# A change to a kernel

A Trainium2 kernel in raw Bass. Each change is traced through the code before it is run; then its result is given, and at the end why.

## The inputs

From the reference program:

~~~python
kernel_name = 'mk_prb_d2_jaxref_r8_40acb0'
~~~

The reference program's inputs, by name, type and shape:

~~~text
L0_attn_x: float32 [4, 512, 128]
L0_attn_W_disp: float32 [128, 256]
L0_attn_W_val: float32 [128, 128]
L0_attn_rel_pos_emb: float32 [64, 16]
L0_attn_W_strain: float32 [16, 16]
L0_attn_W_pos: float32 [16, 16]
L0_attn_W_bond: float32 [16, 1]
L0_attn_W_dmg: float32 [16, 16]
L0_attn_b_dmg: float32 [16]
L0_attn_W_dmg_out: float32 [16, 1]
L0_attn_b_dmg_out: float32 [1]
L0_attn_W_cproj: float32 [128, 128]
L0_ffn_scale: float32 [128]
L0_ffn_gate_w: float32 [16, 128]
L0_ffn_gate_b: float32 [16]
L0_ffn_mlp1_w: float32 [16, 256, 128]
L0_ffn_mlp1_b: float32 [16, 256]
L0_ffn_mlp2_w: float32 [16, 128, 128]
L0_ffn_mlp2_b: float32 [16, 128]
L1_attn_w_qkv: float32 [128, 384]
L1_attn_w_out: float32 [128, 128]
L1_ffn_rw1: float32 [128, 512]
L1_ffn_rb1: float32 [512]
L1_ffn_rw2: float32 [512, 8]
L1_ffn_rb2: float32 [8]
L1_ffn_W1: float32 [8, 128, 512]
L1_ffn_b1: float32 [8, 512]
L1_ffn_W2: float32 [8, 512, 128]
L1_ffn_b2: float32 [8, 128]
~~~

## The kernel

This version passes the check below. Parts that the changes do not touch are left out, as marked.

~~~python
from contextlib import ExitStack
import concourse.bass as bass
from concourse import mybir
F32 = mybir.dt.float32
F32R = mybir.dt.float32r
ALU = mybir.AluOpType
ACT = mybir.ActivationFunctionType
AX = mybir.AxisListType
P = 128
B, T, C = 4, 512, 128
NT = T // P
TT = B * NT
H0, BD, HS = 16, 16, 8
WIN = 64
G = 2
HG = H0 // G
PAD = WIN - 1
TP = PAD + T + 1
JQ = WIN // 4
E0, K0, I0 = 16, 4, 128
LIMIT, ALPHA = 7.0, 1.702
H1, HD = 16, 8
HQ = 4
E1, K1, FF = 8, 2, 512
FQ = FF // P
EPS = 1e-5
MASKED = -3.0e38
RING = 4
SCALE1 = float(C) ** -0.5
class Count:
    def __init__(self, sem):
        self.sem, self.n = sem, 0
    def inc(self, instruction, by=1):
        instruction.then_inc(self.sem, by)
        self.n += by
        return self.n
def chain_of(engine, count):
    def link(instruction):
        engine.wait_ge(count.sem, count.inc(instruction))
    return link
def dram_rows(tensor, offset, dims):
    return bass.AP(tensor=tensor.tensor, offset=tensor.offset + offset, ap=dims)
def build(nc, t_in, out):
    ctx = ExitStack()
    with ctx:
        def sb(name, shape, dt=F32, where=ctx):
            return where.enter_context(nc.sbuf_tensor(name, shape, dt))
        def psum(name, shape, where=ctx):
            return where.enter_context(nc.psum_tensor(name, shape, F32))
        def sem(name):
            return ctx.enter_context(nc.semaphore(name))
        ident = sb("ident", [P, P])
        ACC = sb("ACC", [P, TT, C])
# ... lines 54 to 64 left out
        last = v.max(m8[:, t, :], scores[:, t, :])
# ... lines 66 to 89 left out
def first_layer(nc, t_in, l0, sb, psum, sem, ident, ACC, nhalf, stats, mv, rstd):
# ... lines 91 to 93 left out
    tT = sb("tT", [P, B, T], F32, l0)
    w1T = sb("w1T", [P, E0, I0], F32, l0)
    w2T = sb("w2T", [P, E0, C], F32, l0)
    b1T = sb("b1T", [P, E0], F32, l0)
    route = sb("route", [P, TT, E0], F32, l0)
    wad = sb("wad", [P, G, 2, P], F32, l0)
    PT = sb("PT", [P, WIN], F32, l0)
    lred = sb("lred", [P, 2, 4, 32], F32, l0)
    mz = sb("mz", [P, JQ, WIN], F32, l0)
    bdmg = sb("bdmg", [P, 1], F32, l0)
    bdo = sb("bdo", [P, 1], F32, l0)
    wval = sb("wval", [P, C], F32, l0)
    wcp = sb("wcp", [P, G, C], F32, l0)
    lones = sb("lones", [P, 4, 32], F32, l0)
    AD = sb("AD", [P, 2, B, TP], F32, l0)
    attT = sb("attT", [P, G, 2, T], F32, l0)
    vp = sb("vp", [P, 8, HG, 32], F32, l0)
    Z = sb("Z", [P, JQ, T], F32, l0)
    d_x = [sem(f"d_x{b}") for b in range(B)]
    d_attn_w, d_gate_w, d_mlp_w, d_band0 = sem("d_attn_w"), sem("d_gate_w"), sem("d_mlp_w"), sem("d_band0")
    band = nc.dram_tensor("band", [2, 2, 32, 64, P], F32, kind="Internal").ap()
    with ExitStack() as su:
        X = sb("X", [P, TT, C], F32, su)
        XN = sb("XN", [P, TT, C], F32, su)
        TF = sb("TF", [P, TT, C], F32, su)
# ... lines 119 to 135 left out
        ones8 = sb("ones8", [P, HG], F32, su)
        mt = sb("mt", [WIN, WIN], F32, su)
        mt2 = sb("mt2", [WIN, JQ, 32, 4], F32, su)
        zero = sb("zero", [P, 2048], F32, su)
        ss = sb("ss", [P, TT], F32, su)
        r2 = sb("r2", [P, TT], F32, su)
        gsc = sb("gsc", [P, TT, E0], F32, su)
# ... lines 143 to 149 left out
        S = [psum(f"su{i}", [P, 512], su) for i in range(8)]
        block = su.enter_context(nc.Block())
# ... lines 152 to 161 left out
        def _(sp):
            for b in range(B):
                sp.dma_start(X[:, NT * b:NT * b + NT, :], x[:, NT * b:NT * b + NT, :]).then_inc(d_x[b], 16)
            wd = t_in["L0_attn_W_disp"]
            with nc.allow_non_contiguous_dma(reason="small weights"):
                sp.dma_start(wdisp[:], wd.rearrange("k (g n) -> k g n", g=G)).then_inc(d_attn_w, 16)
                for s, n in enumerate(("L0_attn_W_strain", "L0_attn_W_dmg")):
                    sp.dma_start(wrep[:, s, :], dram_rows(t_in[n], 0, [[0, HG], [BD, BD], [1, BD]])).then_inc(d_attn_w, 16)
                for s, n in enumerate(("L0_attn_W_bond", "L0_attn_W_dmg_out")):
                    sp.dma_start(wcol[:, s:s + 1], dram_rows(t_in[n], 0, [[0, HG], [1, BD], [1, 1]])).then_inc(d_attn_w, 16)
                sp.dma_start(bdmg[:], dram_rows(t_in["L0_attn_b_dmg"], 0, [[0, HG], [1, BD], [1, 1]])).then_inc(d_attn_w, 16)
                sp.dma_start(bdo[:], dram_rows(t_in["L0_attn_b_dmg_out"], 0, [[0, P], [1, 1]])).then_inc(d_attn_w, 16)
                sp.dma_start(rel[:], t_in["L0_attn_rel_pos_emb"]).then_inc(d_attn_w, 16)
                sp.dma_start(wpos[:], dram_rows(t_in["L0_attn_W_pos"], 0, [[BD, BD], [0, HG], [1, BD]])).then_inc(d_attn_w, 16)
                sp.dma_start(wval[:], t_in["L0_attn_W_val"]).then_inc(d_attn_w, 16)
                for half in range(2):
                    sp.dma_start(wcp[64 * half:64 * half + 64, :, :],
                                 t_in["L0_attn_W_cproj"].rearrange("(g r) n -> r g n", g=G)).then_inc(d_attn_w, 16)
                sp.dma_start(gw[:], t_in["L0_ffn_gate_w"]).then_inc(d_gate_w, 16)
                sp.dma_start(gb[:], dram_rows(t_in["L0_ffn_gate_b"], 0, [[0, P], [1, E0]])).then_inc(d_gate_w, 16)
                sp.dma_start(scl[:], dram_rows(t_in["L0_ffn_scale"], 0, [[1, P], [1, 1]])).then_inc(d_gate_w, 16)
                sp.dma_start(w1r[:], dram_rows(t_in["L0_ffn_mlp1_w"], 0, [[2 * C, I0], [2 * I0 * C, E0], [1, C]])).then_inc(d_mlp_w, 16)
                sp.dma_start(w2r[:], t_in["L0_ffn_mlp2_w"].rearrange("e h i -> h e i")).then_inc(d_mlp_w, 16)
                sp.dma_start(b1r[:], t_in["L0_ffn_mlp1_b"]).then_inc(d_mlp_w, 16)
                sp.dma_start(b2r[:], t_in["L0_ffn_mlp2_b"]).then_inc(d_mlp_w, 16)
            sp.wait_ge(zero_ready, 1)
            flat = band.rearrange("a k n r s -> (a k n r s)").rearrange("(p f) -> p f", p=P)
            for i in range(4):
                sp.dma_start(flat[:, 2048 * i:2048 * i + 2048], zero[:]).then_inc(d_band0, 16)
            sp.wait_ge(d_band0, 64)
        @block.gpsimd
        def _(pool):
            link = chain_of(pool, s_pool)
            link(pool.memset(ident[:], 0.0))
            pool.affine_select(out=ident[:], in_=ident[:], compare_op=ALU.not_equal, fill=1.0, base=0,
                               pattern=[[-1, P]], channel_multiplier=1).then_inc(const_ready, 1)
            pool.memset(nhalf[:], -0.5)
            link(pool.memset(ones8[:], 1.0))
            link(pool.affine_select(out=mask8[:], in_=ones8[:], compare_op=ALU.is_ge, fill=0.0, base=0,
                                    pattern=[[-BD, HG]], channel_multiplier=1))
            pool.affine_select(out=mask8[:], in_=mask8[:], compare_op=ALU.is_ge, fill=0.0, base=BD - 1,
                               pattern=[[BD, HG]], channel_multiplier=-1).then_inc(const_ready, 1)
            link(pool.memset(zero[:], 0.0))
            link(pool.affine_select(out=mt[:], in_=zero[0:WIN, 0:WIN], compare_op=ALU.is_ge, fill=MASKED,
                                    base=-PAD, pattern=[[1, WIN]], channel_multiplier=1))
            pool.tensor_copy(mt2[:], mt[:].rearrange("t (q j) -> t q j", j=4).unsqueeze(2).to_broadcast([WIN, JQ, 32, 4])
                             ).then_inc(mt_ready, 1)
            pool.memset(lones[:], 0.0)
            link(pool.memset(vp[:], 0.0))
            for hh in range(4):
                last = pool.memset(lones[:, hh, 8 * hh:8 * hh + 8], 1.0)
            link(last)
            pool.memset(AD[:, :, :, 0:PAD], 0.0)
            pool.memset(AD[:, :, :, PAD + T:TP], 0.0)
            pool.memset(xnT[:, :, 0:PAD], 0.0)
            pool.memset(xnT[:, :, PAD + T:TP], 0.0).then_inc(zero_ready, 1)
            pool.wait_ge(mv_ready, 1)
            link(pool.tensor_scalar(rstd[:], mv[:, :, 1], EPS, 1.0, ALU.add, ALU.mult))
            pool.tensor_tensor(rstd[:], rstd[:], nhalf[:], ALU.pow).then_inc(rstd_ready, 1)
            pool.wait_ge(ss_ready, 1)
            link(pool.tensor_scalar(r2[:], ss[:], 1.0 / C, EPS, ALU.mult, ALU.add))
            pool.tensor_tensor(r2[:], r2[:], nhalf[:], ALU.pow).then_inc(r2_ready, 1)
        @block.vector
        def _(v):
# ... lines 226 to 240 left out
            for s in range(2):
                for a in range(4):
                    last = v.tensor_scalar(lred[:, s, a, a:32:4], mask8[:], wcol[:, s:s + 1], None, ALU.mult)
            v.tensor_scalar(bdo[:], bdo[:], 0.5, None, ALU.mult).then_inc(blk_ready, 1)
            v.wait_ge(rstd_ready, 1)
            for t in range(TT):
                last = v.tensor_scalar(XN[:, t, :], X[:, t, :], mv[:, t, 0:1], rstd[:, t:t + 1], ALU.subtract, ALU.mult)
# ... lines 248 to 278 left out
        def _(act):
            for b in range(B):
                act.wait_ge(xnT_pe, b + 1)
                act.copy(xnT[:, b, PAD:PAD + T], S[2 + b][:, :]).then_inc(xnT_sb, 1)
            act.wait_ge(wt_pe, 1)
            act.copy(wdispT[:], S[6][:, 0:G * P]).then_inc(wt_sb, 1)
            act.wait_ge(wad_pe, 1)
            act.copy(wad[:], S[7][:]).then_inc(wad_sb, 1)
            act.wait_ge(d_gate_w, 48)
            for b in range(B):
                act.wait_ge(tT_pe, b + 1)
                act.activation(tT[:, b, :], S[2 + b][:, :], ACT.Copy, scale=scl[:, 0:1]).then_inc(tT_sb, 1)
            act.wait_ge(exp_ready, 1)
            act.activation(route[:], route[:], ACT.Exp).then_inc(exp_done, 1)
            for i in range(8):
                act.wait_ge(mlp_pe, i + 1)
                dst, e = (w1T, 4 * i) if i < 4 else (w2T, 4 * i - 16)
                act.activation(dst[:, e:e + 4, :].rearrange("p e c -> p (e c)"), S[6 + i % 2][:, :], ACT.Copy,
                               scale=1.0 if i < 4 else (LIMIT + 1.0) / 2).then_inc(mlp_sb, 1)
            for i in range(4):
                act.wait_ge(mzt_pe, i + 1)
                act.copy(mz[:, 4 * i:4 * i + 4, :].rearrange("p q t -> p (q t)"), S[4 + i % 2][:, 0:256]).then_inc(mzt_sb, 1)
# ... lines 301 to 368 left out
    items_reduced, banks_free = sem("items_reduced"), sem("banks_free")
    strain_ready, gelu_done, th_ready = sem("strain_ready"), sem("gelu_done"), sem("th_ready")
    w1_staged, h_ready, xg_ready, sig_ready, s_ready, y_ready, y_used = (
        sem(n) for n in ("w1_staged", "h_ready", "xg_ready", "sig_ready", "s_ready", "y_ready", "y_used"))
    ad_pe, ad_sb = sem("ad_pe"), sem("ad_sb")
    zm_ready, zt_ready, mx_ready, zs_ready, ex_ready = (sem(n) for n in ("zm_ready", "zt_ready", "mx_ready", "zs_ready", "ex_ready"))
    d_out = [sem("d_skew0"), sem("d_skew1")]
    d_in = [sem("d_band_in0"), sem("d_band_in1")]
    band_pe, band_act, band_dve, vw_pe, vw_sb, nd_pe, rc_ready, att_ready = (
        sem(n) for n in ("band_pe", "band_act", "band_dve", "vw_pe", "vw_sb", "nd_pe", "rc_ready", "att_ready"))
    cp_pe = sem("cp_pe")
    for g in range(G):
        with ExitStack() as lp:
            ring = sb(f"ring{g}", [P, RING, 2, B, T], F32, lp)
            xg = sb(f"xg{g}", [P, 2, T], F32, lp)
            t2 = sb(f"t2{g}", [P, 2, T], F32, lp)
            w1s = sb(f"w1s{g}", [P, I0], F32, lp)
            LG = psum(f"LG{g}", [P, 2, 2, T], lp)
            PH = psum(f"PH{g}", [P, 2, T], lp)
            PY = psum(f"PY{g}", [P, 2, 4, C], lp)
            block = lp.enter_context(nc.Block())
            N0 = g * WIN
            Q0 = g * JQ
            U0 = g * 32
            @block.gpsimd
            def _(pool):
                if g == 0:
                    pool.sem_inc(items_reduced, RING)
                    pool.sem_inc(banks_free, 2)
                    pool.sem_inc(y_used, 2)
                    pool.sem_inc(xg_ready, 1)
                def stage(it):
                    pool.tensor_copy(w1s[:], w1T[:, bass.ds(HG * g + it, 1), :]).then_inc(w1_staged, 1)
                stage(0)
                with pool.Fori(0, 7) as it:
                    pool.wait_ge(h_ready, U0 + 4 * it + 4)
                    stage(it + 1)
            @block.vector
            def _(v):
                for i in range(4):
                    v.wait_ge(ad_pe, 8 * g + 2 * i + 2)
                    v.tensor_copy(AD[:, i // 2, 2 * (i % 2) + 1, PAD:PAD + T], LG[:, i % 2, 1, :]).then_inc(ad_sb, 1)
                v.wait_ge(ad_sb, 8 * g + 8)
                def item(n, j):
                    slot = n % RING
                    v.wait_ge(items_reduced, N0 + j + 1)
                    for s, extra in ((0, PT[:, bass.ds(j, 1)]), (1, bdmg[:, 0:1])):
                        v.scalar_tensor_tensor(out=ring[:, slot, s, :, :], in0=AD[:, s, :, bass.ds(j, T)], scalar=extra,
                                               in1=AD[:, s, :, PAD:PAD + T], op0=ALU.add, op1=ALU.subtract
                                               ).then_inc(strain_ready, 1)
                def logits(par, q):
                    v.wait_ge(th_ready, Q0 + q + 1)
                    zq = Z[:, bass.ds(q, 1), :].rearrange("p o t -> p (o t)")
                    v.scalar_tensor_tensor(out=zq, in0=zq, scalar=-5.0, in1=LG[:, par, 0, :], op0=ALU.mult, op1=ALU.add
                                           ).then_inc(banks_free, 1)
                def glu_in(c, it, u):
                    v.wait_ge(h_ready, u + 1)
                    v.tensor_scalar(xg[:, c % 2, :], PH[:, c % 2, :], b1T[:, bass.ds(HG * g + it, 1)], LIMIT,
                                    ALU.add, ALU.min).then_inc(xg_ready, 1)
                def glu_out(c, u):
                    v.wait_ge(sig_ready, u + 1)
                    v.scalar_tensor_tensor(out=xg[:, c % 2, :], in0=t2[:, c % 2, :], scalar=1.0, in1=xg[:, c % 2, :],
                                           op0=ALU.add, op1=ALU.mult).then_inc(s_ready, 1)
                def combine(c, it, u):
                    v.wait_ge(y_ready, u + 1)
                    for i in range(4):
                        a = ACC[:, 4 * c + i, :]
                        ins = v.scalar_tensor_tensor(out=a, in0=PY[:, c % 2, i, :], scalar=route[:, 4 * c + i, bass.ds(HG * g + it, 1)],
                                                     in1=a, op0=ALU.mult, op1=ALU.add)
                    ins.then_inc(y_used, 1)
                def body(it, last=False):
                    j, u = 8 * it, U0 + 4 * it
                    glu_in(0, it, u)
                    item(2, j + 2)
                    glu_out(0, u)
                    item(3, j + 3)
                    glu_in(1, it, u + 1)
                    item(4, j + 4)
                    combine(0, it, u)
                    glu_out(1, u + 1)
                    item(5, j + 5)
                    logits(0, 2 * it)
                    glu_in(2, it, u + 2)
                    item(6, j + 6)
                    combine(1, it, u + 1)
                    glu_out(2, u + 2)
                    glu_in(3, it, u + 3)
                    item(7, j + 7)
                    combine(2, it, u + 2)
                    glu_out(3, u + 3)
                    if not last:
                        item(0, j + 8)
                        item(1, j + 9)
                    combine(3, it, u + 3)
                    logits(1, 2 * it + 1)
                item(0, 0)
                item(1, 1)
                with v.Fori(0, 7) as it:
                    body(it)
                body(7, True)
            @block.scalar
            def _(act):
                for i in range(4):
                    act.wait_ge(ad_pe, 8 * g + 2 * i + 1)
                    act.copy(AD[:, i // 2, 2 * (i % 2), PAD:PAD + T], LG[:, i % 2, 0, :]).then_inc(ad_sb, 1)
                def gelu(n, j):
                    slot = n % RING
                    act.wait_ge(strain_ready, 2 * (N0 + j) + 2)
                    act.activation(ring[:, slot], ring[:, slot], ACT.Gelu).then_inc(gelu_done, 1)
                def tanh(par, q):
                    act.wait_ge(items_reduced, RING + N0 + 4 * q + 4)
                    act.activation(Z[:, bass.ds(q, 1), :].rearrange("p o t -> p (o t)"), LG[:, par, 1, :], ACT.Tanh, bias=bdo[:, 0:1], scale=0.5).then_inc(th_ready, 1)
                def sig(c, u):
                    act.wait_ge(xg_ready, u + 2)
                    act.activation(t2[:, c % 2, :], xg[:, c % 2, :], ACT.Tanh, scale=ALPHA / 2).then_inc(sig_ready, 1)
                def body(it, last=False):
                    j, u = 8 * it, U0 + 4 * it
                    sig(0, u)
                    gelu(1, j + 1)
                    gelu(2, j + 2)
                    sig(1, u + 1)
                    gelu(3, j + 3)
                    gelu(4, j + 4)
                    tanh(0, 2 * it)
                    gelu(5, j + 5)
                    sig(2, u + 2)
                    gelu(6, j + 6)
                    sig(3, u + 3)
                    gelu(7, j + 7)
                    if not last:
                        gelu(0, j + 8)
                    tanh(1, 2 * it + 1)
                gelu(0, 0)
                with act.Fori(0, 7) as it:
                    body(it)
                body(7, True)
            @block.tensor
            def _(pe):
                for i in range(8):
                    s, b = i // 4, i % 4
                    bank = LG[:, (i // 2) % 2, i % 2, :]
                    if i >= 4:
                        pe.wait_ge(ad_sb, 8 * g + 4)
                    pe.matmul(bank, wad[:, g, s, :], xnT[:, b, PAD:PAD + T], start=True, stop=True).then_inc(ad_pe, 1)
                pe.wait_ge(ad_sb, 8 * g + 8)
                def reduce(n, j, q):
                    slot, par = n % RING, (n // 4) % 2
                    if n % 4 == 0:
                        pe.wait_ge(banks_free, Q0 + q + 1)
                    pe.wait_ge(gelu_done, N0 + j + 1)
                    for s in range(2):
                        for b in range(B):
                            mm = pe.matmul(LG[32 * b:32 * b + 32, par, s, :], lred[:, s, n % 4, :], ring[:, slot, s, b, :],
                                           start=(n % 4 == 0), stop=(n % 4 == 3))
                    mm.then_inc(items_reduced, 1)
                def hidden(c, u, staged):
                    pe.wait_ge(w1_staged, staged)
                    pe.wait_ge(xg_ready, u)
                    pe.matmul(PH[:, c % 2, :], w1s[:], tT[:, c, :], start=True, stop=True).then_inc(h_ready, 1)
                def expert_out(c, it, u):
                    pe.wait_ge(s_ready, u + 1)
                    pe.wait_ge(y_used, u + 1)
                    for i in range(4):
                        mm = pe.matmul(PY[:, c % 2, i, :], xg[:, c % 2, P * i:P * i + P], w2T[:, bass.ds(HG * g + it, 1), :].rearrange("p o c -> p (o c)"),
                                       start=True, stop=True)
                    mm.then_inc(y_ready, 1)
                def body(it, last=False):
                    j, u, w = 8 * it, U0 + 4 * it, HG * g + it + 1
                    reduce(0, j, 2 * it)
                    hidden(1, u + 1, w)
                    expert_out(0, it, u)
                    reduce(1, j + 1, 2 * it)
                    reduce(2, j + 2, 2 * it)
                    hidden(2, u + 2, w)
                    expert_out(1, it, u + 1)
                    reduce(3, j + 3, 2 * it)
                    hidden(3, u + 3, w)
                    reduce(4, j + 4, 2 * it + 1)
                    expert_out(2, it, u + 2)
                    reduce(5, j + 5, 2 * it + 1)
                    if not last:
                        hidden(0, u + 4, w + 1)
                    reduce(6, j + 6, 2 * it + 1)
                    expert_out(3, it, u + 3)
                    reduce(7, j + 7, 2 * it + 1)
                hidden(0, U0, HG * g + 1)
                with pe.Fori(0, 7) as it:
                    body(it)
                body(7, True)
        with ExitStack() as sm:
            zs = sb(f"zs{g}", [P, 2, 32, JQ, 4], F32, sm)
            wide = sb(f"wide{g}", [P, 2, 32, P], F32, sm)
            wtT = sb(f"wtT{g}", [P, 32, P], F32, sm)
            mx = sb(f"mx{g}", [P, 2, 32], F32, sm)
            rc = sb(f"rc{g}", [P, 2, P], F32, sm)
            ZT = psum(f"ZT{g}", [P, JQ, P], sm)
            W = [psum(f"W{g}{i}", [P, 4, P], sm) for i in range(4)]
# ... lines 566 to 570 left out
                    weigh(ti)
                    gather(ti - 1)
                gather(NT - 1)
            @block.sync
            def _(sp):
                for ti in range(NT):
                    m, par = M0 + ti, ti % 2
                    sp.wait_ge(ex_ready, m + 1)
                    for k in range(2):
                        dst = dram_rows(band, (par * 2 + k) * 32 * 64 * P, [[P + 1, 64], [64 * P, 32], [1, WIN]])
                        sp.dma_start(dst, zs[64 * k:64 * k + 64, par].rearrange("r n q j -> r n (q j)")).then_inc(d_out[par], 16)
                    sp.wait_ge(d_out[par], 32 * (m // 2 + 1))
                    if ti >= 2:
                        sp.wait_ge(band_pe, 8 * (m - 1))
                    for k in range(2):
                        sp.dma_start(wide[64 * k:64 * k + 64, par], band[par, k].rearrange("n r s -> r n s")).then_inc(d_in[par], 16)
            @block.vector
            def _(v):
                zh = Z[:, :, 0:WIN]
                v.tensor_tensor(zh, zh, mz[:], ALU.add).then_inc(zm_ready, 1)
                def weigh(ti):
                    m, par = M0 + ti, ti % 2
                    v.wait_ge(zt_ready, m + 1)
                    zt = ZT[:].rearrange("p q (n j) -> p n q j", j=4)
                    v.tensor_reduce(mx[:, par], zt, AX.XY, ALU.max).then_inc(mx_ready, 1)
                    v.wait_ge(mx_ready, m + 1)
                    if ti >= 2:
                        v.wait_ge(d_out[par], 32 * (m // 2))
                    v.tensor_tensor(zs[:, par], zt, mx[:, par].unsqueeze(2).unsqueeze(3).to_broadcast([P, 32, JQ, 4]),
                                    ALU.subtract).then_inc(zs_ready, 1)
                def gather(ti):
                    m = M0 + ti
                    for i in range(1, 8, 2):
                        v.wait_ge(band_pe, 8 * m + i + 1)
                        v.tensor_copy(wtT[:, 4 * i:4 * i + 4, :], W[i % 2][:]).then_inc(band_dve, 1)
                    v.wait_ge(nd_pe, m + 1)
                    v.reciprocal(rc[:], W[3][:, 0:2, :]).then_inc(rc_ready, 1)
                    v.wait_ge(rc_ready, m + 1)
                    v.tensor_tensor(attT[:, g, :, P * ti:P * ti + P], W[3][:, 2:4, :], rc[:], ALU.mult).then_inc(att_ready, 1)
                steps(weigh, gather)
            @block.scalar
            def _(act):
                def weigh(ti):
                    m, par = M0 + ti, ti % 2
                    act.wait_ge(zs_ready, m + 1)
                    act.activation(zs[:, par], zs[:, par], ACT.Exp).then_inc(ex_ready, 1)
                def gather(ti):
                    m = M0 + ti
                    act.wait_ge(vw_pe, m + 1)
                    act.wait_ge(nd_pe, m)
                    for hh in range(4):
                        ins = act.copy(vp[:, :, hh:HG:4, 8 * hh:8 * hh + 8],
                                       W[2][:].rearrange("p a c -> p (a c)").rearrange("p (n h e) -> p n h e", n=8, e=HS)[:, :, hh:HG:4, :])
                    ins.then_inc(vw_sb, 1)
                    for i in range(0, 8, 2):
                        act.wait_ge(band_pe, 8 * m + i + 1)
                        act.copy(wtT[:, 4 * i:4 * i + 4, :], W[i % 2][:]).then_inc(band_act, 1)
                steps(weigh, gather)
            @block.tensor
            def _(pe):
                def weigh(ti):
                    m = M0 + ti
                    pe.wait_ge(zs_ready, m)
                    for q in range(JQ):
                        mm = pe.transpose(ZT[:, q, :], Z[:, q, P * ti:P * ti + P], ident[:])
                    mm.then_inc(zt_ready, 1)
# ... lines 637 to 673 left out
    with ExitStack() as cp:
        O = [psum(f"O{i}", [P, 4, C], cp) for i in range(4)]
        block = cp.enter_context(nc.Block())
        @block.tensor
        def _(pe):
            for b in range(B):
                r = 64 * (b % 2)
                for i in range(NT):
                    for g in range(G):
                        mm = pe.matmul(O[b][:, i, :], attT[r:r + 64, g, b // 2, P * i:P * i + P], wcp[r:r + 64, g, :],
                                       start=(g == 0), stop=(g == G - 1))
                mm.then_inc(cp_pe, 1)
        @block.vector
        def _(v):
            for b in range(B):
                v.wait_ge(cp_pe, b + 1)
                a = ACC[:, NT * b:NT * b + NT, :]
                v.tensor_tensor(a, a, O[b][:], ALU.add)
def second_layer(nc, t_in, out, l1, sb, psum, sem, ident, ACC, nhalf, stats, mv, rstd):
# ... lines 693 to 712 left out
    with ExitStack() as su:
        wqkv = sb("wqkv", [P, 3, C], F32, su)
        XN = sb("XN2", [P, TT, C], F32, su)
# ... lines 716 to 718 left out
        HR = sb("HR", [P, FQ, B, T], F32, su)
# ... lines 720 to 727 left out
        S = [psum(f"sv{i}", [P, 512], su) for i in range(8)]
        block = su.enter_context(nc.Block())
# ... lines 730 to 736 left out
        def _(sp):
            with nc.allow_non_contiguous_dma(reason="small weights"):
                sp.dma_start(wqkv[:], t_in["L1_attn_w_qkv"].rearrange("k (s n) -> k s n", s=3)).then_inc(d_w[0], 16)
                sp.dma_start(wv[:], t_in["L1_attn_w_qkv"][:, 2 * C:3 * C]).then_inc(d_w[0], 16)
                sp.dma_start(rw1[:], t_in["L1_ffn_rw1"]).then_inc(d_w[0], 16)
                sp.dma_start(rb1r[:], t_in["L1_ffn_rb1"].rearrange("(a p) -> a p", p=P)).then_inc(d_w[0], 16)
                sp.dma_start(rw2[:], t_in["L1_ffn_rw2"].rearrange("(a p) e -> p a e", p=P)).then_inc(d_w[0], 16)
                sp.dma_start(rb2[:], dram_rows(t_in["L1_ffn_rb2"], 0, [[0, P], [1, E1]])).then_inc(d_w[0], 16)
                sp.dma_start(b1r[:], t_in["L1_ffn_b1"].rearrange("e (a p) -> (e a) p", p=P)).then_inc(d_w[0], 16)
                sp.dma_start(b2r1[:], t_in["L1_ffn_b2"]).then_inc(d_w[0], 16)
                sp.dma_start(W1[:], t_in["L1_ffn_W1"].rearrange("e k f -> k e f")).then_inc(d_w[1], 16)
                sp.dma_start(W2[:], t_in["L1_ffn_W2"].rearrange("e (a p) c -> p e a c", p=P)).then_inc(d_w[1], 16)
                sp.wait_ge(w_zero, 1)
                wout = t_in["L1_attn_w_out"].rearrange("(q h e) n -> h e q n", q=HQ, e=HD)
                for hh in range(4):
                    sp.dma_start(wo[32 * hh:32 * hh + HD, :, :], wout[hh]).then_inc(d_w[2], 16)
            sp.wait_ge(d_w[1], 32)
            sp.wait_ge(d_w[2], 64)
# ... lines 755 to 789 left out
        def _(v):
            link = chain_of(v, s_dve)
            for t in range(TT):
                last = v.bn_stats(stats[:, t, :], ACC[:, t, :])
            link(last)
            for t in range(TT):
                last = v.bn_aggr(mv[:, t, :], stats[:, t, :])
            last.then_inc(mv_ready, 1)
            v.wait_ge(rstd_ready, 1)
            for t in range(TT):
                last = v.tensor_scalar(XN[:, t, :], ACC[:, t, :], mv[:, t, 0:1], rstd[:, t:t + 1], ALU.subtract, ALU.mult)
            last.then_inc(xn_ready, 1)
            v.wait_ge(b_pe, 1)
            v.tensor_copy(b1c[:].rearrange("p e a -> p (e a)"), S[0][:, 0:E1 * FQ])
            v.tensor_copy(rb1c[:], S[0][:, 64:64 + FQ]).then_inc(b_sb, 1)
            v.wait_ge(sc_pe, 1)
            v.wait_ge(w_ready, 1)
            link(v.tensor_tensor(sc[:], S[1][:, 0:TT * E1].rearrange("p (t e) -> p t e", e=E1),
                                 rb2[:].unsqueeze(1).to_broadcast([P, TT, E1]), ALU.add))
            top_k_route(v, link, sc, gate, m8, gt, eq, c0, c1, small, E1, K1, exp_ready, exp_done).then_inc(gate_ready, 1)
            for i in range(4):
                v.wait_ge(gt_pe, i + 1)
                v.tensor_copy(gateT[:, 4 * i:4 * i + 4, :].rearrange("e t p -> e (t p)"), S[2 + i % 2][0:E1, :]).then_inc(gt_sb, 1)
            for i in range(4):
                v.wait_ge(b2_pe, i + 1)
                a = ACC[:, 4 * i:4 * i + 4, :].rearrange("p t c -> p (t c)")
                v.tensor_tensor(a, a, S[2 + i % 2][:, :], ALU.add).then_inc(b2_sb, 1)
        @block.scalar
        def _(act):
            for b in range(B):
                act.wait_ge(xT_pe, b + 1)
                act.copy(xT[:, b, :], S[2 + b][:, :]).then_inc(xT_sb, 1)
            act.wait_ge(b_sb, 1)
            for i in range(16):
                a, b = i % 4, i // 4
                act.wait_ge(hr_pe, i + 1)
                act.activation(HR[:, a, b, :], S[2 + i % 6][:, :], ACT.Relu, bias=rb1c[:, a:a + 1]).then_inc(hr_sb, 1)
            act.wait_ge(exp_ready, 1)
            act.activation(gate[:], gate[:], ACT.Exp).then_inc(exp_done, 1)
# ... lines 829 to 864 left out
    KS = sb("KS", [P, HQ, T], F32R, l1)
    QS = sb("QS", [P, HQ, T], F32R, l1)
    hi = sb("hi", [P, 2, 2, T], F32, l1)
    XB = sb("XB", [P, T], F32, l1)
    VA = sb("VA", [P, NT, H1, 32], F32, l1)
    MX = sb("MX", [P, NT, HQ, 4], F32, l1)
    NX = sb("NX", [P, NT, HQ, 4, 32], F32, l1)
    EX = sb("EX", [P, 2, 4, NT, T], F32, l1)
    ND = sb("ND", [P, 2, T], F32, l1)
    RC = sb("RC", [P, T], F32, l1)
    AT = sb("AT", [P, HQ, T], F32, l1)
    HB = sb("HB", [P, 2, FQ, T], F32, l1)
    SS = psum("SS", [P, 2, 2, T], l1)
    PHh = psum("PHh", [P, 2, T], l1)
    PYy = psum("PYy", [P, 4, C], l1)
    PN = psum("PN", [P, T], l1)
    block = l1.enter_context(nc.Block())
# ... lines 882 to 887 left out
    USES = len(tasks)
# ... lines 889 to 894 left out
    h_ready, h_relu, y_ready, y_used, d_done = (sem(n) for n in ("h_ready1", "h_relu", "y_ready1", "y_used1", "d_done"))
    UH, UE = E1 * FQ, E1
    def slot_of(name):
        return use[name] % 2
    def is_filled(b, name):
        return USES * b + use[name] + 1
    def may_fill(b, name):
        return (USES // 2) * b + use[name] // 2 + 1
    def is_emptied(b, name):
        return may_fill(b, name) + 1
# ... lines 905 to 908 left out
    def pieces(first, end):
        return [(*blocks[n // 4], n % 4) for n in range(first, end)]
    def after_scores(h):
        return 12 + 3 * h // 2, 12 + 3 * (h + 1) // 2
    @block.sync
    def _(sp):
        with sp.Fori(0, B) as b:
            sp.wait_ge(freed[slot_of("o")], is_emptied(b, "o"))
            sp.dma_start(outd[:, bass.ds(NT * b, NT), :], ACC[:, bass.ds(NT * b, NT), :]).then_inc(d_done, 16)
        sp.wait_ge(d_done, 16 * B)
    @block.gpsimd
    def _(pool):
        pool.sem_inc(freed[0], 1)
        pool.sem_inc(freed[1], 1)
        pool.sem_inc(h_relu, 2)
        pool.sem_inc(y_ready, 2)
        pool.sem_inc(y_used, 1)
        pool.sem_inc(nd_copied, 1)
        pool.sem_inc(at_ready, 2)
        pool.memset(NX[:], 0.0)
        pool.memset(VA[:], 0.0).then_inc(ms_ready, 1)
        pool.wait_ge(ms_ready, 1)
        pool.memset(VA[:, :, :, HD:HD + 1], 1.0).then_inc(ms_ready, 1)
    @block.tensor
    def _(pe):
        def fill(b, name):
            pe.wait_ge(freed[slot_of(name)], may_fill(b, name))
            return SS[:, slot_of(name), :, :]
# ... lines 937 to 1138 left out
_OUT = ((B, T, C), "float32")
def kernel(**inputs):
# ... lines 1141 to 1145 left out
    for name in inputs:
        a = np.ascontiguousarray(inputs[name])
        arrays[f"in_{name}"] = a
        handles[name] = nc.dram_tensor(f"in_{name}", a.shape, mybir.dt.from_np(a.dtype), kind="ExternalInput").ap()
    out = nc.dram_tensor("out", _OUT[0], F32, kind="ExternalOutput").ap()
# ... lines 1151 to 1153 left out
~~~

## The check

Each version is built for the chip and then run in the instruction-level simulator with its race detector on. The run must end, and the outputs must be finite and agree with the reference within bounds. A version can fail by a data race, a semaphore race, a deadlock, NaN or inf, wrong values, a read of memory that it has not written, or a refusal by the build. The simulator fills memory that was never written with NaN and refuses most reads of bytes that still belong to an earlier tile.

## Change 1, to the kernel above

~~~diff
--- before.py
+++ after.py
@@ -26,6 +26,8 @@
 EPS = 1e-5
 MASKED = -3.0e38
 RING = 4
+PE_ITEMS = (1, 4, 6)
+NPE = len(PE_ITEMS)
 SCALE1 = float(C) ** -0.5
 class Count:
     def __init__(self, sem):
@@ -105,9 +107,10 @@
     wval = sb("wval", [P, C], F32, l0)
     wcp = sb("wcp", [P, G, C], F32, l0)
     lones = sb("lones", [P, 4, 32], F32, l0)
+    DHL = sb("DHL", [P, 2, B, TP], F32R, l0)
+    eyes = sb("eyes", [P, 2, P], F32R, l0)
     AD = sb("AD", [P, 2, B, TP], F32, l0)
     attT = sb("attT", [P, G, 2, T], F32, l0)
-    vp = sb("vp", [P, 8, HG, 32], F32, l0)
     Z = sb("Z", [P, JQ, T], F32, l0)
     d_x = [sem(f"d_x{b}") for b in range(B)]
     d_attn_w, d_gate_w, d_mlp_w, d_band0 = sem("d_attn_w"), sem("d_gate_w"), sem("d_mlp_w"), sem("d_band0")
@@ -136,7 +139,6 @@
         ones8 = sb("ones8", [P, HG], F32, su)
         mt = sb("mt", [WIN, WIN], F32, su)
         mt2 = sb("mt2", [WIN, JQ, 32, 4], F32, su)
-        zero = sb("zero", [P, 2048], F32, su)
         ss = sb("ss", [P, TT], F32, su)
         r2 = sb("r2", [P, TT], F32, su)
         gsc = sb("gsc", [P, TT, E0], F32, su)
@@ -187,7 +189,7 @@
             sp.wait_ge(zero_ready, 1)
             flat = band.rearrange("a k n r s -> (a k n r s)").rearrange("(p f) -> p f", p=P)
             for i in range(4):
-                sp.dma_start(flat[:, 2048 * i:2048 * i + 2048], zero[:]).then_inc(d_band0, 16)
+                sp.dma_start(flat[:, 2048 * i:2048 * i + 2048], Z[:, 0:4, :].rearrange("p q t -> p (q t)")).then_inc(d_band0, 16)
             sp.wait_ge(d_band0, 64)
         @block.gpsimd
         def _(pool):
@@ -201,13 +203,12 @@
                                     pattern=[[-BD, HG]], channel_multiplier=1))
             pool.affine_select(out=mask8[:], in_=mask8[:], compare_op=ALU.is_ge, fill=0.0, base=BD - 1,
                                pattern=[[BD, HG]], channel_multiplier=-1).then_inc(const_ready, 1)
-            link(pool.memset(zero[:], 0.0))
-            link(pool.affine_select(out=mt[:], in_=zero[0:WIN, 0:WIN], compare_op=ALU.is_ge, fill=MASKED,
+            link(pool.memset(Z[:, 0:4, :], 0.0))
+            link(pool.affine_select(out=mt[:], in_=Z[0:WIN, 0, 0:WIN], compare_op=ALU.is_ge, fill=MASKED,
                                     base=-PAD, pattern=[[1, WIN]], channel_multiplier=1))
             pool.tensor_copy(mt2[:], mt[:].rearrange("t (q j) -> t q j", j=4).unsqueeze(2).to_broadcast([WIN, JQ, 32, 4])
                              ).then_inc(mt_ready, 1)
-            pool.memset(lones[:], 0.0)
-            link(pool.memset(vp[:], 0.0))
+            link(pool.memset(lones[:], 0.0))
             for hh in range(4):
                 last = pool.memset(lones[:, hh, 8 * hh:8 * hh + 8], 1.0)
             link(last)
@@ -241,6 +242,8 @@
             for s in range(2):
                 for a in range(4):
                     last = v.tensor_scalar(lred[:, s, a, a:32:4], mask8[:], wcol[:, s:s + 1], None, ALU.mult)
+            v.tensor_copy(eyes[:, 0, :], ident[:])
+            v.tensor_scalar(eyes[:, 1, :], ident[:], -1.0, None, ALU.mult)
             v.tensor_scalar(bdo[:], bdo[:], 0.5, None, ALU.mult).then_inc(blk_ready, 1)
             v.wait_ge(rstd_ready, 1)
             for t in range(TT):
@@ -370,13 +373,14 @@
     strain_ready, gelu_done, th_ready = sem("strain_ready"), sem("gelu_done"), sem("th_ready")
     w1_staged, h_ready, xg_ready, sig_ready, s_ready, y_ready, y_used = (
         sem(n) for n in ("w1_staged", "h_ready", "xg_ready", "sig_ready", "s_ready", "y_ready", "y_used"))
-    ad_pe, ad_sb = sem("ad_pe"), sem("ad_sb")
+    ad_pe, ad_sb, dh_ready, dl_ready = sem("ad_pe"), sem("ad_sb"), sem("dh_ready"), sem("dl_ready")
+    sd_ready, sd_taken = sem("sd_ready"), sem("sd_taken")
     zm_ready, zt_ready, mx_ready, zs_ready, ex_ready = (sem(n) for n in ("zm_ready", "zt_ready", "mx_ready", "zs_ready", "ex_ready"))
     d_out = [sem("d_skew0"), sem("d_skew1")]
     d_in = [sem("d_band_in0"), sem("d_band_in1")]
     band_pe, band_act, band_dve, vw_pe, vw_sb, nd_pe, rc_ready, att_ready = (
         sem(n) for n in ("band_pe", "band_act", "band_dve", "vw_pe", "vw_sb", "nd_pe", "rc_ready", "att_ready"))
-    cp_pe = sem("cp_pe")
+    vp_zero, cp_pe = sem("vp_zero"), sem("cp_pe")
     for g in range(G):
         with ExitStack() as lp:
             ring = sb(f"ring{g}", [P, RING, 2, B, T], F32, lp)
@@ -384,22 +388,32 @@
             t2 = sb(f"t2{g}", [P, 2, T], F32, lp)
             w1s = sb(f"w1s{g}", [P, I0], F32, lp)
             LG = psum(f"LG{g}", [P, 2, 2, T], lp)
-            PH = psum(f"PH{g}", [P, 2, T], lp)
-            PY = psum(f"PY{g}", [P, 2, 4, C], lp)
+            SD = psum(f"SD{g}", [P, 2, T], lp)
+            PH = psum(f"PH{g}", [P, T], lp)
+            PY = psum(f"PY{g}", [P, 4, C], lp)
             block = lp.enter_context(nc.Block())
             N0 = g * WIN
             Q0 = g * JQ
             U0 = g * 32
+            D0 = g * 8
+            def runs(engine, body):
+                with engine.Fori(0, 3) as it:
+                    body(it, 32, 32)
+                body(3, 32, 0)
+                with engine.Fori(4, 7) as it:
+                    body(it, 0, 0)
+                body(7, 0, None)
             @block.gpsimd
             def _(pool):
                 if g == 0:
                     pool.sem_inc(items_reduced, RING)
                     pool.sem_inc(banks_free, 2)
-                    pool.sem_inc(y_used, 2)
+                    pool.sem_inc(y_used, 1)
                     pool.sem_inc(xg_ready, 1)
                 def stage(it):
                     pool.tensor_copy(w1s[:], w1T[:, bass.ds(HG * g + it, 1), :]).then_inc(w1_staged, 1)
                 stage(0)
+                pool.memset(Z[:, 0:8, 0:32], 0.0)
                 with pool.Fori(0, 7) as it:
                     pool.wait_ge(h_ready, U0 + 4 * it + 4)
                     stage(it + 1)
@@ -409,21 +423,23 @@
                     v.wait_ge(ad_pe, 8 * g + 2 * i + 2)
                     v.tensor_copy(AD[:, i // 2, 2 * (i % 2) + 1, PAD:PAD + T], LG[:, i % 2, 1, :]).then_inc(ad_sb, 1)
                 v.wait_ge(ad_sb, 8 * g + 8)
-                def item(n, j):
+                def item(n, j, t0):
                     slot = n % RING
                     v.wait_ge(items_reduced, N0 + j + 1)
                     for s, extra in ((0, PT[:, bass.ds(j, 1)]), (1, bdmg[:, 0:1])):
-                        v.scalar_tensor_tensor(out=ring[:, slot, s, :, :], in0=AD[:, s, :, bass.ds(j, T)], scalar=extra,
-                                               in1=AD[:, s, :, PAD:PAD + T], op0=ALU.add, op1=ALU.subtract
-                                               ).then_inc(strain_ready, 1)
-                def logits(par, q):
+                        if s == 0 or n not in PE_ITEMS:
+                            ins = v.scalar_tensor_tensor(out=ring[:, slot, s, :, t0:T], in0=AD[:, s, :, bass.ds(j + t0, T - t0)],
+                                                         scalar=extra, in1=AD[:, s, :, PAD + t0:PAD + T],
+                                                         op0=ALU.add, op1=ALU.subtract)
+                    ins.then_inc(strain_ready, 1)
+                def logits(par, q, t0):
                     v.wait_ge(th_ready, Q0 + q + 1)
-                    zq = Z[:, bass.ds(q, 1), :].rearrange("p o t -> p (o t)")
-                    v.scalar_tensor_tensor(out=zq, in0=zq, scalar=-5.0, in1=LG[:, par, 0, :], op0=ALU.mult, op1=ALU.add
+                    zq = Z[:, bass.ds(q, 1), t0:T].rearrange("p o t -> p (o t)")
+                    v.scalar_tensor_tensor(out=zq, in0=zq, scalar=-5.0, in1=LG[:, par, 0, t0:T], op0=ALU.mult, op1=ALU.add
                                            ).then_inc(banks_free, 1)
                 def glu_in(c, it, u):
                     v.wait_ge(h_ready, u + 1)
-                    v.tensor_scalar(xg[:, c % 2, :], PH[:, c % 2, :], b1T[:, bass.ds(HG * g + it, 1)], LIMIT,
+                    v.tensor_scalar(xg[:, c % 2, :], PH[:], b1T[:, bass.ds(HG * g + it, 1)], LIMIT,
                                     ALU.add, ALU.min).then_inc(xg_ready, 1)
                 def glu_out(c, u):
                     v.wait_ge(sig_ready, u + 1)
@@ -433,75 +449,88 @@
                     v.wait_ge(y_ready, u + 1)
                     for i in range(4):
                         a = ACC[:, 4 * c + i, :]
-                        ins = v.scalar_tensor_tensor(out=a, in0=PY[:, c % 2, i, :], scalar=route[:, 4 * c + i, bass.ds(HG * g + it, 1)],
+                        ins = v.scalar_tensor_tensor(out=a, in0=PY[:, i, :], scalar=route[:, 4 * c + i, bass.ds(HG * g + it, 1)],
                                                      in1=a, op0=ALU.mult, op1=ALU.add)
                     ins.then_inc(y_used, 1)
-                def body(it, last=False):
+                def body(it, t0, t0_next):
                     j, u = 8 * it, U0 + 4 * it
                     glu_in(0, it, u)
-                    item(2, j + 2)
+                    item(2, j + 2, t0)
                     glu_out(0, u)
-                    item(3, j + 3)
+                    item(3, j + 3, t0)
                     glu_in(1, it, u + 1)
-                    item(4, j + 4)
+                    item(4, j + 4, t0)
                     combine(0, it, u)
                     glu_out(1, u + 1)
-                    item(5, j + 5)
-                    logits(0, 2 * it)
+                    item(5, j + 5, t0)
+                    logits(0, 2 * it, t0)
                     glu_in(2, it, u + 2)
-                    item(6, j + 6)
+                    item(6, j + 6, t0)
                     combine(1, it, u + 1)
                     glu_out(2, u + 2)
                     glu_in(3, it, u + 3)
-                    item(7, j + 7)
+                    item(7, j + 7, t0)
                     combine(2, it, u + 2)
                     glu_out(3, u + 3)
-                    if not last:
-                        item(0, j + 8)
-                        item(1, j + 9)
+                    if t0_next is not None:
+                        item(0, j + 8, t0_next)
+                        item(1, j + 9, t0_next)
                     combine(3, it, u + 3)
-                    logits(1, 2 * it + 1)
-                item(0, 0)
-                item(1, 1)
-                with v.Fori(0, 7) as it:
-                    body(it)
-                body(7, True)
+                    logits(1, 2 * it + 1, t0)
+                item(0, 0, 32)
+                v.wait_ge(dh_ready, g + 1)
+                v.tensor_tensor(DHL[:, 1], AD[:, 1], DHL[:, 0].bitcast(F32), ALU.subtract).then_inc(dl_ready, 1)
+                item(1, 1, 32)
+                runs(v, body)
             @block.scalar
             def _(act):
                 for i in range(4):
                     act.wait_ge(ad_pe, 8 * g + 2 * i + 1)
                     act.copy(AD[:, i // 2, 2 * (i % 2), PAD:PAD + T], LG[:, i % 2, 0, :]).then_inc(ad_sb, 1)
-                def gelu(n, j):
-                    slot = n % RING
-                    act.wait_ge(strain_ready, 2 * (N0 + j) + 2)
-                    act.activation(ring[:, slot], ring[:, slot], ACT.Gelu).then_inc(gelu_done, 1)
-                def tanh(par, q):
+                def gelu(n, it, t0):
+                    j, slot = 8 * it + n, n % RING
+                    act.wait_ge(strain_ready, N0 + j + 1)
+                    if n not in PE_ITEMS:
+                        tiles = ring[:, slot, :, :, t0:T]
+                        act.activation(tiles, tiles, ACT.Gelu).then_inc(gelu_done, 1)
+                        return
+                    f = 2 * (NPE * (D0 + it) + PE_ITEMS.index(n))
+                    act.wait_ge(sd_ready, f + 1)
+                    act.activation(ring[:, slot, 1, 0:2, t0:T], SD[:, :, t0:T], ACT.Gelu, bias=bdmg[:, 0:1]).then_inc(sd_taken, 1)
+                    tiles = ring[:, slot, 0, :, t0:T]
+                    act.activation(tiles, tiles, ACT.Gelu)
+                    act.wait_ge(sd_ready, f + 2)
+                    act.activation(ring[:, slot, 1, 2:4, t0:T], SD[:, :, t0:T], ACT.Gelu, bias=bdmg[:, 0:1]).then_inc(gelu_done, 1)
+                def tanh(par, q, t0):
                     act.wait_ge(items_reduced, RING + N0 + 4 * q + 4)
-                    act.activation(Z[:, bass.ds(q, 1), :].rearrange("p o t -> p (o t)"), LG[:, par, 1, :], ACT.Tanh, bias=bdo[:, 0:1], scale=0.5).then_inc(th_ready, 1)
+                    act.activation(Z[:, bass.ds(q, 1), t0:T].rearrange("p o t -> p (o t)"), LG[:, par, 1, t0:T], ACT.Tanh,
+                                   bias=bdo[:, 0:1], scale=0.5).then_inc(th_ready, 1)
                 def sig(c, u):
                     act.wait_ge(xg_ready, u + 2)
                     act.activation(t2[:, c % 2, :], xg[:, c % 2, :], ACT.Tanh, scale=ALPHA / 2).then_inc(sig_ready, 1)
-                def body(it, last=False):
-                    j, u = 8 * it, U0 + 4 * it
+                def body(it, t0, t0_next):
+                    u = U0 + 4 * it
                     sig(0, u)
-                    gelu(1, j + 1)
-                    gelu(2, j + 2)
+                    gelu(1, it, t0)
+                    gelu(2, it, t0)
                     sig(1, u + 1)
-                    gelu(3, j + 3)
-                    gelu(4, j + 4)
-                    tanh(0, 2 * it)
-                    gelu(5, j + 5)
+                    gelu(3, it, t0)
+                    gelu(4, it, t0)
+                    tanh(0, 2 * it, t0)
+                    gelu(5, it, t0)
                     sig(2, u + 2)
-                    gelu(6, j + 6)
+                    gelu(6, it, t0)
                     sig(3, u + 3)
-                    gelu(7, j + 7)
-                    if not last:
-                        gelu(0, j + 8)
-                    tanh(1, 2 * it + 1)
-                gelu(0, 0)
-                with act.Fori(0, 7) as it:
-                    body(it)
-                body(7, True)
+                    gelu(7, it, t0)
+                    if t0_next is not None:
+                        gelu(0, it + 1, t0_next)
+                    tanh(1, 2 * it + 1, t0)
+                act.wait_ge(ad_sb, 8 * g + 8)
+                if g:
+                    act.wait_ge(items_reduced, RING + N0)
+                act.copy(DHL[:, 0], AD[:, 1]).then_inc(dh_ready, 1)
+                gelu(0, 0, 32)
+                runs(act, body)
             @block.tensor
             def _(pe):
                 for i in range(8):
@@ -511,51 +540,71 @@
                         pe.wait_ge(ad_sb, 8 * g + 4)
                     pe.matmul(bank, wad[:, g, s, :], xnT[:, b, PAD:PAD + T], start=True, stop=True).then_inc(ad_pe, 1)
                 pe.wait_ge(ad_sb, 8 * g + 8)
-                def reduce(n, j, q):
+                def reduce(n, j, q, t0):
                     slot, par = n % RING, (n // 4) % 2
                     if n % 4 == 0:
                         pe.wait_ge(banks_free, Q0 + q + 1)
                     pe.wait_ge(gelu_done, N0 + j + 1)
                     for s in range(2):
                         for b in range(B):
-                            mm = pe.matmul(LG[32 * b:32 * b + 32, par, s, :], lred[:, s, n % 4, :], ring[:, slot, s, b, :],
+                            mm = pe.matmul(LG[32 * b:32 * b + 32, par, s, t0:T], lred[:, s, n % 4, :], ring[:, slot, s, b, t0:T],
                                            start=(n % 4 == 0), stop=(n % 4 == 3))
                     mm.then_inc(items_reduced, 1)
+                def strain(n, it, half, t0):
+                    if half:
+                        pe.wait_ge(sd_taken, NPE * (D0 + it) + PE_ITEMS.index(n) + 1)
+                    for part in range(2):
+                        for i in range(2):
+                            pe.matmul(SD[:, i, t0:T], eyes[:, 0, :], DHL[:, part, 2 * half + i, bass.ds(8 * it + n + t0, T - t0)],
+                                      start=(part == 0), stop=False)
+                    for part in range(2):
+                        for i in range(2):
+                            mm = pe.matmul(SD[:, i, t0:T], eyes[:, 1, :], DHL[:, part, 2 * half + i, PAD + t0:PAD + T],
+                                           start=False, stop=(part == 1))
+                    mm.then_inc(sd_ready, 1)
                 def hidden(c, u, staged):
                     pe.wait_ge(w1_staged, staged)
-                    pe.wait_ge(xg_ready, u)
-                    pe.matmul(PH[:, c % 2, :], w1s[:], tT[:, c, :], start=True, stop=True).then_inc(h_ready, 1)
+                    pe.wait_ge(xg_ready, u + 1)
+                    pe.matmul(PH[:], w1s[:], tT[:, c, :], start=True, stop=True).then_inc(h_ready, 1)
                 def expert_out(c, it, u):
                     pe.wait_ge(s_ready, u + 1)
                     pe.wait_ge(y_used, u + 1)
                     for i in range(4):
-                        mm = pe.matmul(PY[:, c % 2, i, :], xg[:, c % 2, P * i:P * i + P], w2T[:, bass.ds(HG * g + it, 1), :].rearrange("p o c -> p (o c)"),
+                        mm = pe.matmul(PY[:, i, :], xg[:, c % 2, P * i:P * i + P], w2T[:, bass.ds(HG * g + it, 1), :].rearrange("p o c -> p (o c)"),
                                        start=True, stop=True)
                     mm.then_inc(y_ready, 1)
-                def body(it, last=False):
+                def body(it, t0, t0_next):
                     j, u, w = 8 * it, U0 + 4 * it, HG * g + it + 1
-                    reduce(0, j, 2 * it)
+                    reduce(0, j, 2 * it, t0)
+                    strain(1, it, 1, t0)
                     hidden(1, u + 1, w)
                     expert_out(0, it, u)
-                    reduce(1, j + 1, 2 * it)
-                    reduce(2, j + 2, 2 * it)
+                    reduce(1, j + 1, 2 * it, t0)
+                    strain(4, it, 0, t0)
+                    reduce(2, j + 2, 2 * it, t0)
                     hidden(2, u + 2, w)
                     expert_out(1, it, u + 1)
-                    reduce(3, j + 3, 2 * it)
+                    reduce(3, j + 3, 2 * it, t0)
+                    strain(4, it, 1, t0)
                     hidden(3, u + 3, w)
-                    reduce(4, j + 4, 2 * it + 1)
+                    reduce(4, j + 4, 2 * it + 1, t0)
+                    strain(6, it, 0, t0)
                     expert_out(2, it, u + 2)
-                    reduce(5, j + 5, 2 * it + 1)
-                    if not last:
+                    reduce(5, j + 5, 2 * it + 1, t0)
+                    strain(6, it, 1, t0)
+                    if t0_next is not None:
                         hidden(0, u + 4, w + 1)
-                    reduce(6, j + 6, 2 * it + 1)
+                    reduce(6, j + 6, 2 * it + 1, t0)
+                    if t0_next is not None:
+                        strain(1, it + 1, 0, t0_next)
                     expert_out(3, it, u + 3)
-                    reduce(7, j + 7, 2 * it + 1)
+                    reduce(7, j + 7, 2 * it + 1, t0)
                 hidden(0, U0, HG * g + 1)
-                with pe.Fori(0, 7) as it:
-                    body(it)
-                body(7, True)
+                pe.wait_ge(dl_ready, g + 1)
+                strain(1, 0, 0, 32)
+                runs(pe, body)
         with ExitStack() as sm:
+            vp = sb(f"vp{g}", [P, 8, HG, 32], F32, sm)
             zs = sb(f"zs{g}", [P, 2, 32, JQ, 4], F32, sm)
             wide = sb(f"wide{g}", [P, 2, 32, P], F32, sm)
             wtT = sb(f"wtT{g}", [P, 32, P], F32, sm)
@@ -571,6 +620,9 @@
                     weigh(ti)
                     gather(ti - 1)
                 gather(NT - 1)
+            @block.gpsimd
+            def _(pool):
+                pool.memset(vp[:], 0.0).then_inc(vp_zero, 1)
             @block.sync
             def _(sp):
                 for ti in range(NT):
@@ -617,6 +669,7 @@
                 def gather(ti):
                     m = M0 + ti
                     act.wait_ge(vw_pe, m + 1)
+                    act.wait_ge(vp_zero, g + 1)
                     act.wait_ge(nd_pe, m)
                     for hh in range(4):
                         ins = act.copy(vp[:, :, hh:HG:4, 8 * hh:8 * hh + 8],
~~~

### Trace

1. Hunks in order.
 - `PE_ITEMS = (1, 4, 6)` and `NPE` = 3 are added.
 - `DHL` (F32R, [P,2,B,576]) and `eyes` (F32R) are added to `l0`; `vp` and `zero` go.
 - The band DMAs and `mt` read `Z[:, 0:4, :]`, and `link` moves to the `lones` memset.
 - DVE writes `eyes`.
 - Semaphores `dh_ready`, `dl_ready`, `sd_ready`, `sd_taken`, `vp_zero` are added.
 - PSUM gains `SD`; `PH` and `PY` become single; `y_used` is seeded with 1.
 - `runs` splits the loop with `t0`; Pool clears `Z[:, 0:8, 0:32]`.
 - DVE `item` skips s=1 for PE items, with one `strain_ready` per item; ScalarE `gelu` reads `SD`; PE gets `strain`; `hidden` waits on `u + 1`.
 - `vp{g}` moves to `sm`, with a Pool memset and a ScalarE wait.

2. Setup. Is Z zero when the DMA reads it? `link(pool.memset(Z[:, 0:4, :], 0.0))` waits for completion, and `zero_ready` comes later on Pool. The 4x512 columns match the old 2048. `sp.wait_ge(d_band0, 64)` ends the reads before the block ends. `lones` is complete before its ones are written, through its own link. `eyes` reads `ident`; the wait on `const_ready` is in left-out lines, but the preceding `lred` ops read `mask8`, whose increment follows the identity's on Pool. The printed part shows no gap.

3. Space. PSUM: LG 4 banks, SD 2, PH 1, PY 1 make 8, the full count. SBUF per partition: outer 512 + 8192 + about 640 = 9344; small `l0` tensors 35144; AD 18432; DHL 18432; eyes 1024; attT 8192; Z 32768; `xnT` (declaration unseen, taken as [P,B,TP]) 9216. That is 132552. The loop adds 65536+4096+4096+512 = 74240, giving 206792. `sm` adds zs 16384, wide 32768, wtT 16384, mx 256, rc 1024, vp 8192 = 75008, giving 207560. The usable space is about 208 KiB, so about 5,200 remain, less any unseen tensor. Setup loses `zero` and `vp` (16384) and gains 19456; its full sum cannot be formed.

4. Single PH and PY. PH: `xg_ready` is seeded 1, so `wait_ge(xg_ready, u + 1)` means u `glu_in`s are done: every earlier reader of PH. For hidden(1) at it=0 that is 2, glu_in(0) done. PY: seed 1 and `y_used >= u + 1` mean u combines. At g=1, U0=32 and both counters stand at 33, as needed. `sig` waits u+2, its own glu_in. xg half reuse: glu_in(2) follows combine(0), which waited for expert_out(0)'s `y_ready`; glu_in(0) of the next trip follows combine(2). Ordered.

5. SD counts. Item n gives two `sd_ready` and one `sd_taken`. First trip, n=1: f=0, waits 1 and 2, `sd_taken` 1. n=4: f=2; n=6: f=4. Trip 4: n=1 has f=24. At g=1, D0=8 gives f=48 after 8x3x2=48. All agree. Does half 0 of the next item overwrite half 1 before ScalarE has read it? strain(4,it,0) follows reduce(1), which waits `gelu_done` = N0+j+2, on gelu(1)'s final SD read. strain(6,it,0) follows reduce(4); strain(1,it+1,0) follows reduce(6). Half 1 waits `sd_taken`. No bank collision remains.

6. SD flags. Each bank gets one `start=True` (part 0, eye), then part 1, then two negated terms, the last with stop. One group per bank, so the zero-region rule holds. Value: hi+lo at column j+t minus hi+lo at PAD+t, with `bdmg` as bias, which equals the removed DVE expression. The low part restores what F32R rounding of the high part lost. Operands are both F32R, output 480 or 512 fp32 inside one bank.

7. DHL writers. ScalarE waits `ad_sb` 8g+8, so all AD halves are in, pads from setup. DVE waits `dh_ready` g+1, then writes the low part; PE waits `dl_ready` g+1, which implies the high one. At g=1 ScalarE waits `items_reduced` 68, which follows every g=0 strain on PE's in-order matmuls.

8. Ring. Does ScalarE write `ring[:, slot, 1]` while PE still reads item j-4? ScalarE waits `strain_ready` N0+j+1; DVE's item had waited `items_reduced` N0+j+1, seeded 4, thus item j-4 reduced. One increment per item matches. For ordinary items the increment is on the second DVE op, behind the first in a FIFO queue, as `combine` does. The three ScalarE ops of a PE item touch disjoint parts and the last carries `gelu_done`.

9. Deadlock, middle trip. gelu(1)'s second half needs strain(1,it,1), behind reduce(0), which needs gelu(0), issued earlier, and logits(0, 2it-2). strain(1,it,1) needs gelu(1)'s first half, behind sig(0), behind glu_in(0), whose hidden(0) ran in the previous trip. gelu(4) needs strain(4,it,1), behind expert_out(1) and reduce(3): sig(1) and gelu(3) precede gelu(4), and combine(0) precedes glu_out(1). hidden(3) needs glu_in(2), behind logits(0), behind tanh(0), behind gelu(4); strain(4,it,1) stands before hidden(3), so no cycle. gelu(6) needs strain(6,it,1), behind expert_out(2): glu_out(2) needs sig(2), before gelu(6), and combine(1) needs expert_out(1), behind logits(0), glu_in(2) and item(6). hidden(0) next needs glu_in(3), which needs hidden(3) only. expert_out(3) needs combine(2) and sig(3), both free. DVE's item(1, j+9) needs item j+5, reduced before expert_out(3). The last trip drops next-trip calls on all three engines alike.

10. t0. Trips 0-2 use 32/32, trip 3 uses 32/0, trips 4-6 0/0, trip 7 ends. Items j ≤ 31 are masked for t < 63-j, at least t < 32, so skipping columns 0-31 is exact. Z there, q 0 to 7, is finite through Pool's memset; `mz` then adds MASKED. Does that memset race with tanh or logits? For q < 8 they start at column 32; for q ≥ 8 the rows differ. Ring and LG are read from t0 only; q=8 starts full width with start=True.

11. `vp`: Pool's `vp_zero` g+1 precedes ScalarE's copies, and PE's reads come through `vw_sb` (partly left out). Each g has one increment. Block ends order memory reuse between the engines' compute instructions here, as the un-incremented final ACC adds already need.

12. Weighing: every count and edge closes. The riskiest new access is the SD half-bank refill, closed by `pe.wait_ge(sd_taken, ...)` and by reduce's `gelu_done` wait. Remaining doubt lies in SBUF slack of about 5 KiB and F32R operand rules at odd register offsets, on which the Trainium skill states only element alignment. The forecast is a pass.

Verdict before the run: it passes the check (chance of passing: 82 in 100).

### Result

The version passed the check.

## Why change 1 passed

A near version produced NaN or inf:

~~~text
NonfiniteError: ZT1 has 32768 nonfinite elements, 12.5%
~~~

From that version to this one:

~~~diff
--- before.py
+++ after.py
@@ -198,5 +198,4 @@
             pool.affine_select(out=ident[:], in_=ident[:], compare_op=ALU.not_equal, fill=1.0, base=0,
                                pattern=[[-1, P]], channel_multiplier=1).then_inc(const_ready, 1)
-            pool.memset(Z[:, 4:8, 0:32], 0.0)
             pool.memset(nhalf[:], -0.5)
             link(pool.memset(ones8[:], 1.0))
@@ -415,4 +414,5 @@
                     pool.tensor_copy(w1s[:], w1T[:, bass.ds(HG * g + it, 1), :]).then_inc(w1_staged, 1)
                 stage(0)
+                pool.memset(Z[:, 0:8, 0:32], 0.0)
                 with pool.Fori(0, 7) as it:
                     pool.wait_ge(h_ready, U0 + 4 * it + 4)
~~~

The change skips columns 0 to 31 of `Z` for q 0 to 7: `tanh` and `logits` start at `t0` = 32 in trips 0 to 3. `v.tensor_tensor(zh, zh, mz[:], ALU.add)` still adds into all of columns 0 to 63, in place, once per group. For those items every column below 32 is masked (j at most 31, t below 63 - j), so each skipped element receives `MASKED`.

The near version cleared these elements only in setup, `Z[:, 0:4, :]` and `Z[:, 4:8, 0:32]`. Group 0 works: 0 + (-3.0e38) is finite. Nothing rewrites the elements before group 1 adds `MASKED` again. The sum, -6.0e38, is outside the fp32 range and becomes -inf, and the transpose carries it into `ZT1`.

The message fits in count: 8 q x 32 columns x 128 partitions = 32768, and `ZT1` has 128 x 16 x 128 = 262144 elements, of which that is 12.5%. The name is group 1's; `ZT0` is not named.

In the passing version `pool.memset(Z[:, 0:8, 0:32], 0.0)` stands inside the `for g` block, so each group starts at 0. Before the change `tanh` rewrote whole rows each group. The deciding rule comes from the code: an in-place add of a mask as large as -3.0e38, two of which leave the fp32 range, needs a fresh base every group.

On a chip. No chip run of this version is shown, and a pass in the simulator leaves that open.

The trace in hindsight. The forecast was right. Step 10 decided it only in part: it names Pool's memset as what keeps `Z` finite, but never asks what group 1 would find there, so the doubled `MASKED` goes unseen. Step 9 says glu_in(3) "needs hidden(3) only"; on the DVE queue it also stands behind `glu_out(2, u + 2)`, which waits for sig(2). That adds no cycle, since sig(2) precedes gelu(6). The SBUF sum (207560, about 5,200 left) recounts correctly, with `xnT`'s shape guessed; the pass settles the space and F32R doubts for the build. The `const_ready` wait in step 2 and PE's `vp` reads in step 11 rest on left-out lines. Step 11 also leans on block ends ordering memory reuse, because older code needs it.

To carry over. When a change stops writing part of a buffer that a later in-place add still covers, follow that part through the second group: a clear done once in setup is not enough if the add leaves -3.0e38 behind.
